# A change to a kernel

A Trainium2 kernel in raw Bass. Each change is traced through the code before it is run; then its result is given, and at the end why.

## The inputs

From the reference program:

~~~python
kernel_name = 'mk_recurrent_d1_jaxref_r4_06ed44'
~~~

The reference program's inputs, by name, type and shape:

~~~text
L0_attn_x: float32 [2, 4096, 256]
L0_attn_wq: float32 [256, 256]
L0_attn_bq: float32 [256]
L0_attn_wk: float32 [256, 256]
L0_attn_bk: float32 [256]
L0_attn_wv: float32 [256, 256]
L0_attn_bv: float32 [256]
L0_attn_wo: float32 [256, 256]
L0_attn_bo: float32 [256]
L0_attn_dw_w: float32 [256, 1, 3]
L0_attn_dw_b: float32 [256]
L0_attn_pw_w: float32 [192, 256]
L0_attn_pw_b: float32 [192]
L0_attn_rel_scale: float32 []
L0_ffn_Wr: float32 [8, 256]
L0_ffn_br: float32 [8]
L0_ffn_Wl1: float32 [8, 256, 1024]
L0_ffn_bl1: float32 [8, 1024]
L0_ffn_Wl2: float32 [8, 512, 256]
L0_ffn_bl2: float32 [8, 256]
L0_ffn_biases_N: float32 [8]
~~~

## The kernel

This version passes the check below. Parts that the changes do not touch are left out, as marked.

~~~python
from contextlib import ExitStack
import concourse.bass as bass
import numpy as np
from concourse import mybir
P = 128
F32 = mybir.dt.float32
BF16 = mybir.dt.bfloat16
I32 = mybir.dt.int32
U32 = mybir.dt.uint32
ACT = mybir.ActivationFunctionType
ALU = mybir.AluOpType
AX = mybir.AxisListType
ds = bass.ds
BATCH, SEQ, D = 2, 4096, 256
TOKENS = BATCH * SEQ
TILES = TOKENS // P
KC = D // P
HEADS, SAMPLES = 16, 12
DH = D // HEADS
HR = HEADS * SAMPLES
RHO, MAX_OFFSET = 2.0, 6.0
REACH = int(RHO + MAX_OFFSET)
LN_EPS = 1e-5
EXPERTS, HID, TOPK = 8, 512, 2
NB = 3
HC = HID // P
GROUP = 4
GTOK = GROUP * P
GROUPS_PER_SEQ = SEQ // GTOK
SLOT_PAIRS = TOKENS * TOPK // (2 * P) + EXPERTS - 1
PAIR = 2 * P
SLOTS = SLOT_PAIRS * PAIR
LOW = P
HIGH = SLOTS // LOW
LISTED = TOPK * TILES
COUNT_AT = 1
OPEN_AT = 6
# ... lines 38 to 43 stand in the diff
SPARE = PAIR
GSLOTS = 4
STEPS = TILES // GROUP
TH = GROUP * HEADS
PAIRS = TH * SAMPLES
NJ = 2 * REACH + 1
KNOTS = 2 * REACH
SCALE = float(DH) ** -0.5
HSLOTS = 4
LAG = 2
BLOCKS = 4
RB = SAMPLES // BLOCKS
BQ = BLOCKS * TH
BLOCK_KNOTS = KNOTS - BLOCKS
PARTS = 14
WBLOCKS = 2
WSUB = BLOCKS // WBLOCKS
W_KNOTS = KNOTS - WBLOCKS
HALF_PAIRS = PAIRS // 2
SUB = 32
SUBS = P // SUB
KEYS = SUB + 2 * REACH
BAND = HEADS * KEYS
ROWS = 2 * KEYS
HPAIRS = HEADS // 2
HALF = HPAIRS * DH
RG = P // (2 * DH)
SLOPES = P + 2 * REACH - 1
SKEYS = SUB + 2 * REACH - 1
S_ROW = SKEYS * HPAIRS
# ... lines 74 to 79 left out
W2_F, W1_F, HID_F = HC * EXPERTS * D, 2 * KC * 2 * HID, 4 * HC * PAIR
ACT_F, XS_F, YS_F = 2 * HC * PAIR, 2 * 2 * XROW, 2 * 2 * D
# ... lines 82 to 90 left out
PLACES = ("half products", "products", "half scores", "scores", "weights 0", "weights 1", "weights 2", "weights 3", "end")
# ... lines 92 to 117 left out
def front_block(nc, io, dram, keep):
    with ExitStack() as ctx:
        def sb(name, shape, dt=F32):
            return ctx.enter_context(nc.sbuf_tensor(name, shape, dt))
        def ps(name, shape, dt=F32):
            return ctx.enter_context(nc.psum_tensor(name, shape, dt))
        def sem(name):
            return keep["sems"].enter_context(nc.semaphore(name))
# ... lines 126 to 167 left out
        tile_row = sb("tile_row", [1, SLOT_PAIRS])
        tile_exp = sb("tile_exp", [1, SLOT_PAIRS])
# ... lines 170 to 272 left out
        def _(sp):
            def load_x(n):
                sp.dma_start(x_in(n), io["x"][rows_of(n), :].rearrange("(a p) c -> p a c", p=P)).then_inc(
# ... lines 276 to 286 left out
                sp.dma_start(bass.AP(dram["S"].tensor, (n * GROUP + a) * S_TILE, [[S_ROW, P], [4 * S_BLOCK, HALVES], [1, S_ROW]]),
                             Sx[:, a]).then_inc(sx_stored[a], 16)
# ... lines 289 to 307 left out
            sp.dma_start(bias_in[:, 0:D], io["b_l2"]).then_inc(bias_loaded, 16)
            sp.wait_ge(bias_zeroed, 1)
            sp.dma_start(bias_in[0:1, D:], io["b_o"][None, :]).then_inc(bias_loaded, 16)
            for n in range(STEPS):
# ... lines 312 to 316 left out
                if n == 1:
                    sp.dma_start(sel_bias[:], io["sel_bias"].partition_broadcast(P)).then_inc(weights_in, 16)
                    sp.dma_start(dw_w[:], io["dw_w"].rearrange("(k p) n -> p k n", p=P)).then_inc(weights_in, 16)
                    sp.dma_start(dw_b[:], io["dw_b"].rearrange("(k p) -> p k", p=P),
                                 allow_slow_non_contiguous=True).then_inc(weights_in, 16)
                    sp.dma_start(pw_w[:], io["pw_wT"].rearrange("(k p) n -> p k n", p=P)).then_inc(weights_in, 16)
                    sp.dma_start(pw_b[:], io["pw_b"].partition_broadcast(P)).then_inc(weights_in, 16)
# ... lines 324 to 338 left out
            for k in range(EARLY_W2, HC):
# ... lines 340 to 344 left out
        def _(pool):
# ... lines 346 to 350 left out
            for row, rows in ((0, REACH), (REACH + TOKENS, TAIL)):
                pool.dma_start(dram["v"][row:row + rows, :], zeros[0:rows, :]).then_inc(pads_set, 16)
            nc.gpsimd.memset(ones[:], 1.0).then_inc(consts, 1)
            pool.wait_ge(consts, 1)
            nc.gpsimd.affine_select(out=below[:], in_=ones[:], compare_op=ALU.is_gt, fill=0.0, base=0,
                                    pattern=[[1, P]], channel_multiplier=-1).then_inc(consts, 1)
            nc.gpsimd.iota(rows_i[:], pattern=[[-1, EXPERTS]], base=EXPERTS, channel_multiplier=0).then_inc(consts, 1)
            nc.gpsimd.iota(base_i[:], pattern=[[P, SEQ // P]], base=0, channel_multiplier=1).then_inc(consts, 1)
            nc.gpsimd.iota(keep["tile_exp"][:], pattern=[[PAIR, SLOT_PAIRS]], base=0, channel_multiplier=0).then_inc(consts, 1)
            nc.gpsimd.iota(head_i[:], pattern=[[0, 1]], base=0, channel_multiplier=1).then_inc(consts, 1)
            nc.gpsimd.iota(spare_i[:].rearrange("p (n s) -> p n s", s=2), pattern=[[0, HIGH // 2], [P, 2]], base=0,
                           channel_multiplier=1).then_inc(consts, 1)
            nc.gpsimd.iota(token_i[:].rearrange("p (k t) -> p k t", k=TOPK), pattern=[[0, TOPK], [P, TILES]], base=-TOKENS,
                           channel_multiplier=1).then_inc(consts, 1)
            pool.wait_ge(consts, CONSTS)
            pool.dma_start(dram["list"].rearrange("(p n) o -> p (n o)", p=P), spare_i[:]).then_inc(list_set, 16)
            pool.wait_ge(gates_ready, 1)
            for q in range(4):
                some = slice(q * TILES // 4, (q + 1) * TILES // 4)
                pool.dma_start(dram["xn"][0:TOKENS].rearrange("(t p) c -> p t c", p=P)[:, some, D:], scores[:, some]).then_inc(gates_stored, 16)
            pool.wait_ge(list_set, 16)
            pool.wait_ge(list_rows, 1)
            def scatter(some):
                for c in some:
                    nc.gpsimd.indirect_dma_start(
                        out=dram["list"], out_offset=bass.IndirectOffsetOnAxis(ap=list_row[:, c:c + 1], axis=0),
                        in_=token_i[:, c:c + 1], in_offset=None).then_inc(scattered, 16)
            def first_w1():
                pool.wait_ge(experts_known, 1)
                pool.wait_ge(s_done, EARLY_FROM * GROUP)
                for n in range(2):
                    e = pool.value_load(keep["tile_exp"][0:1, n:n + 1], min_val=0, max_val=EXPERTS - 1)
                    pool.dma_start(keep["w1"][:, 1 - n], io["w_l1"][ds(e, 1), :, :].rearrange("o (k p) n -> p (o k) n", p=P)).then_inc(
                        keep["w1_loaded"][n], 16)
            def clear_moe(q):
                pool.wait_ge(pos_ready, 3 * q + 3)
                some = slice(q * TILES // 4, (q + 1) * TILES // 4)
                pool.dma_start(dram["moe"][0:TOKENS].rearrange("(t p) c -> p t c", p=P)[:, some],
                               zeros[:, None, :].broadcast_to([P, TILES // 4, D])).then_inc(pads_set, 16)
            for q in range(4):
                scatter(range(q * LISTED // 4, min((q + 1) * LISTED // 4, LISTED - 8)))
                clear_moe(q)
                if q == 2:
                    first_w1()
            scatter(range(LISTED - 8, LISTED))
            pool.dma_start(dram["moe"][TOKENS:, :].rearrange("(s p) c -> p s c", p=P), zeros[:, None, :].broadcast_to([P, 2, D])).then_inc(pads_set, 16)
            pool.dma_start(dram["xn"][TOKENS:, 0:D].rearrange("(s p) c -> p s c", p=P), zeros[:, None, :].broadcast_to([P, 2, D])).then_inc(pads_set, 16)
            pool.dma_start(dram["xn"][TOKENS:, D:].rearrange("(s p) c -> p s c", p=P),
                           zeros[:, None, 0:EXPERTS].broadcast_to([P, 2, EXPERTS])).then_inc(pads_set, 16)
            pool.wait_ge(scattered, 16 * LISTED)
            pool.dma_start(spare_i[:], dram["list"].rearrange("(p n) o -> p (n o)", p=P)).then_inc(list_loaded, 16)
            pool.wait_ge(gates_stored, 16 * 4)
            pool.wait_ge(pads_set, 16 * 9)
            for u in range(2):
                pool.wait_ge(xn_stored[u], 16 * (STEPS // 2))
            pool.wait_ge(tokens_known, 1)
            for n in range(2):
                for s in range(2):
                    nc.gpsimd.indirect_dma_start(
                        out=keep["xs"][:, n, s], out_offset=None, in_=dram["xn"],
                        in_offset=bass.IndirectOffsetOnAxis(ap=keep["inv"][:, 2 * n + s:2 * n + s + 1], axis=0)).then_inc(
                            keep["xs_loaded"][n], 16)
        @block.scalar
        def _(act):
            act.dma_start(wvr[:], io["w_vrT"].rearrange("(k p) n -> p k n", p=P)).then_inc(weights_in, 16)
            act.dma_start(wqk[:, :, 0:D], io["w_qkT"].rearrange("(k p) n -> p k n", p=P)[:, :, 0:D]).then_inc(weights_in, 16)
            act.dma_start(wqk[:, :, D:], io["w_qkT"].rearrange("(k p) n -> p k n", p=P)[:, :, D:]).then_inc(weights_in, 16)
            act.dma_start(keep["rel"][:], io["rel_scale"].partition_broadcast(P)).then_inc(weights_in, 16)
            act.dma_start(keep["b1"][:], io["b_l1T"].rearrange("e p c -> p e c")).then_inc(weights_in, 16)
            act.dma_start(br_bc[:], io["b_r"].partition_broadcast(P)).then_inc(weights_in, 16)
            act.dma_start(bqk_col[:], io["b_qk"].rearrange("(k p) -> p k", p=P),
# ... lines 422 to 527 left out
        def _(pe):
# ... lines 529 to 537 left out
            def values(n):
# ... lines 539 to 541 left out
                for b in range(2):
                    if n > 0:
                        pe.wait_ge(v_ready, 2 * (n - 1) + b + 1)
                    for a in range(2 * b, 2 * b + 2):
                        for c in range(KC):
                            mm = nc.tensor.matmul(pS[:, a, 0:D + EXPERTS], qT[:, c, qcol(n) + a * P:qcol(n) + (a + 1) * P],
                                                  wvr[:, c], start=(c == 0), stop=(c == KC - 1))
                    mm.then_inc(vr_done, 1)
            def project(m, o):
                for c in range(KC):
# ... lines 552 to 555 left out
                    first = (1 - o) * D + c * P
                    for k in range(KC):
                        mm = nc.tensor.matmul(pQK[:, c], wqk[:, k, first:first + P], qT[:, k, qcol(m):qcol(m) + GTOK],
                                              start=(k == 0), stop=(k == KC - 1))
                    mm.then_inc(qk_done, 1)
            def head_scores(n, a):
# ... lines 562 to 569 left out
                for c in range(KC):
                    for s in range(SUBS):
                        col = (c * HALVES + s // 2) * SKEYS
                        key = kcol(n) - REACH + a * P + s * SUB
                        for g in range(RG):
                            rows = slice(2 * DH * g, 2 * DH * (g + 1))
                            mm = nc.tensor.matmul(pS[s % 2 * 2 * SUB:(s % 2 + 1) * 2 * SUB, g, col:col + SKEYS],
                                                  qm[rows, a // 2, c, a % 2 * SUBS + s].rearrange("p f r -> p (f r)"),
                                                  kT[rows, c, key:key + SKEYS], start=True, stop=True)
                mm.then_inc(s_done, 1)
            def offsets(n, h):
# ... lines 581 to 583 left out
                for a in range(2):
                    tok = (2 * h + a) * P
                    for c in range(KC):
                        mm = nc.tensor.matmul(pOff[:, a * HR:(a + 1) * HR], conv[:, n % 2, c, tok:tok + P], pw_w[:, c],
                                              start=(c == 0), stop=(c == KC - 1))
                mm.then_inc(off_done, 1)
# ... lines 590 to 631 left out
        def _(dve):
# ... lines 633 to 694 left out
            def positions(n):
                edges = sum(m % GROUPS_PER_SEQ in EDGES for m in range(n))
# ... lines 697 to 838 left out
def mix_block(nc, io, dram, keep):
    with ExitStack() as ctx:
        def sb(name, shape, dt=F32):
            return ctx.enter_context(nc.sbuf_tensor(name, shape, dt))
        def ps(name, shape, dt=F32):
            return ctx.enter_context(nc.psum_tensor(name, shape, dt))
        def sem(name):
            return keep["sems"].enter_context(nc.semaphore(name))
        UNIT_F, LATE_F = GROUP * D, 2 * SUBS * D
        assert W2_F == MOE_SLOTS * UNIT_F and W1_F == 2 * LATE_F and W1_AT + LATE_F + ROW_SLOTS * UNIT_F <= SHARED_F
        shared, w2, w1, xs = keep["shared"], keep["w2"], keep["w1"], keep["xs"]
        hid = shared[:, HID_AT:HID_AT + HID_F].rearrange("p (h c n) -> p h c n", h=HSLOTS, c=HC)
        act_a = shared[:, ACT_AT:ACT_AT + ACT_F].rearrange("p (u c n) -> p u c n", u=2, c=HC)
# ... lines 852 to 855 left out
        proj = shared[:, W1_AT + LATE_F:W1_AT + LATE_F + ROW_SLOTS * UNIT_F].rearrange("p (k a c) -> p k a c", k=ROW_SLOTS, a=GROUP)
        wo = sb("wo", [P, KC, D])
        bv = sb("bv", [P, KC])
        b1, rel_low, rel_fall, shift = keep["b1"], keep["rel_low"], keep["rel_fall"], keep["shift"]
        b1sel = sb("b1sel", [P, 2, 2 * HC])
        b2 = sb("b2", [NB, EXPERTS, D], BF16)
        bo = sb("bo", [NB, D], BF16)
        ones3 = sb("ones3", [NB, P], BF16)
        xsT = sb("xsT", [P, KC, PAIR])
        slope = keep["slope"][:].rearrange("p (g j h) -> p g j h", j=KNOTS, h=HPAIRS)
        bend = sb("bend", [P, NJ, TH])
        G = bend
        posn, pos = keep["posn"], keep["posw"]
        posT = sb("posT", [P, RB, BLOCKS, TH])
        parts = sb("parts", [P, PARTS, PAIRS])
        score = sb("score", [P, PAIRS])
        base = sb("base3", [P, BLOCKS, TH])
        last4 = sb("last4", [P, BLOCKS, TH])
        tail4 = sb("tail4", [P, BLOCKS, TH])
        offset = sb("offset", [P, BLOCKS, TH])
        prob = sb("prob", [P, PAIRS])
        pair_terms = parts[:].rearrange("p j (g s h) -> p (j g) s h", s=WSUB, h=HEADS)
        row_terms = parts[:].rearrange("p j (a r b s h) -> p (j a) r b s h", a=GROUP, r=RB, b=WBLOCKS, h=HEADS)[:, :, :, :, 0]
        sums = parts[:].rearrange("p j (a r b s h) -> p j a r b s h", a=GROUP, r=RB, b=WBLOCKS, h=HEADS)[:, :, :, 0, :, 0]
        gsel = sb("gsel", [P, GSLOTS, 2])
        smax = sb("smax", [P, TH])
        mass = sb("mass", [P, WBLOCKS, TH])
        gslope = sb("gslope", [P, KNOTS + 2, TH])
        wgt = sb("wgt", [P, GROUP, KEYS, HEADS])
# ... lines 885 to 890 stand in the diff
        pB = ps("pB", [P, HC, PAIR])
        pY = ps("pY", [P, 2, D])
        pBT = ps("pBT", [P, SUBS, P])
        pO = ps("pO", [P, 2, D])
        pT = [[pBT, pX[:].rearrange("p k (i n) -> p (k i) n", n=P)],
              [pA[:, 2 * c:2 * c + 2].rearrange("p k (i n) -> p (k i) n", n=P) for c in range(KC)]]
        pV = [pB[:, 2 * u] for u in range(2)]
        pJ = [pY[:, 0], pO[:, 0]]
        w1_loaded, w2_loaded, xs_loaded = keep["w1_loaded"], keep["w2_loaded"], keep["xs_loaded"]
        wo_loaded = sem("wo_loaded")
        consts = sem("mix_consts")
        go = sem("go3")
        b_loaded = sem("b_loaded")
        xsT_done = sem("xsT_done")
        xsT_ready = sem("xsT_ready")
        a_done = sem("a_done")
        b_done = sem("b_done")
        a_ready = sem("a_ready")
        b_ready = sem("b_ready")
        hid_ready = sem("hid_ready")
        y_done = sem("y_done")
        ys_ready = sem("ys_ready")
        ys_stored = [sem(f"ys_stored{u}") for u in range(2)]
        s_loaded = keep["s_loaded"]
        s_used = sem("s_used")
        ends_taken = sem("ends_taken")
        posT_ready = sem("posT_ready")
        posn_loaded = keep["posn_loaded"]
        pos_loaded = keep["pos_loaded"]
        scored = sem("scored")
        leaned = sem("leaned")
        shift_ready = sem("shift_ready")
        prob_ready = sem("prob_ready")
        w_ready = sem("w_ready")
        w_stored = sem("w_stored")
        zeroed = sem("zeroed")
        band_loaded = [sem(f"band_loaded{f}") for f in range(BAND_SLOTS)]
        v_loaded = [sem(f"v_loaded{f}") for f in range(BAND_SLOTS)]
        bt_done = sem("bt_done")
        bt_ready = sem("bt_ready")
        pv_done = sem("pv_done")
        outT_ready = sem("outT_ready")
        pj_done = sem("pj_done")
        pj_ready = sem("pj_ready")
        gate_taken = sem("gate_taken")
        moe_loaded = [sem(f"moe_loaded{k}") for k in range(MOE_SLOTS)]
        end_w_stored = sem("end_w_stored")
        end_pos_loaded = sem("end_pos_loaded")
        end_s_loaded = sem("end_s_loaded")
        end_posn_loaded = sem("end_posn_loaded")
        filled = sem("filled")
        moe_ready = sem("moe_ready")
        out_ready = sem("out_ready")
        out_stored = [sem(f"out_stored{u}") for u in range(ROW_SLOTS)]
# ... lines 945 to 950 stand in the diff
                eng.wait_ge(stored, count)
        def keys_of(n, e):
            return bass.AP(dram["v"].tensor, n * P * D + e * HALF, [[D, KEYS], [SUB * D, SUBS], [1, HALF]])
        def band_of(n, s):
            return bass.AP(dram["band"].tensor, (n * P + s) * BAND, [[BAND_SKEW, SUB], [1, BAND]])
        LAST = STEPS - 1
        CHAIN = 4 + 1 + 7 + 6 + 4 + 2
        BY_SP = STEPS - 4
        def slot_v(f):
            return v[:, f] if f < 2 else late_v[:, f - 2]
        def unit_rows(t, k):
            return t[k * GTOK:(k + 1) * GTOK, :].rearrange("(a p) c -> p a c", p=P)
        def pos_in(it):
            return dram["pos"][ds(it * GTOK, GTOK), :].rearrange("(a p) c -> p a c", p=P)
        @block.sync
        def _(sp):
            def load_slope(it):
                for to, rows in keep["slopes_in"](it):
                    sp.dma_start(to, rows).then_inc(s_loaded, 16)
                sp.dma_start(posn.rearrange("p (a c) -> p a c", a=GROUP), pos_in(it)).then_inc(posn_loaded, 16)
            def reload_slope(it):
                sp.wait_ge(s_used, it)
                sp.wait_ge(ends_taken, it)
                sp.wait_ge(posT_ready, it)
                load_slope(it)
            def load_pos(it):
                sp.dma_start(pos.rearrange("p (a c) -> p a c", a=GROUP), pos_in(it)).then_inc(pos_loaded, 16)
            def store_weights(group):
                sp.wait_ge(w_ready, group + 1)
                sp.dma_start(dram["band"][ds(group * GTOK, GTOK), :].rearrange("(a p) c -> p a c", p=P),
                             wgt[:].rearrange("p a k h -> p a (k h)")).then_inc(w_stored, 16)
            def fill_out(it):
                sp.dma_start(io["out"][ds(it * GTOK, GTOK), :].rearrange("(p a) c -> p (a c)", p=P),
                             io["x"][ds(it * GTOK, GTOK), :].rearrange("(p a) c -> p (a c)", p=P)).then_inc(filled, 16)
# ... lines 985 to 1001 left out
            reload_slope(1)
            sp.dma_start(wo[:], io["w_oT"].rearrange("(k p) n -> p k n", p=P)).then_inc(wo_loaded, 16)
            sp.dma_start(bo[:], dram["bias"][:, 0, D:]).then_inc(wo_loaded, 16)
            sp.dma_start(bv[:], io["b_v"].rearrange("(k p) -> p k", p=P), allow_slow_non_contiguous=True).then_inc(wo_loaded, 16)
            reload_slope(2)
            with sp.Fori(0, STEPS - BY_SP + 1) as it:
                store_weights(it)
                load_pos(it + 1)
                reload_slope(it + 3)
                fill_out(it)
                fill_out(it + BY_SP - 1)
            with sp.Fori(STEPS - BY_SP + 1, BY_SP - 1) as it:
                store_weights(it)
                load_pos(it + 1)
                reload_slope(it + 3)
                fill_out(it)
            for n in range(BAND_SLOTS):
                tile_in(n)
            store_weights(BY_SP - 1)
            load_pos(BY_SP)
            reload_slope(BY_SP + 2)
            for n in range(BAND_SLOTS, TILES):
                tile_in(n)
        @block.gpsimd
        def _(pool):
            def load_xs(n, u):
                for s in range(2):
                    nc.gpsimd.indirect_dma_start(
                        out=xs[:, u, s], out_offset=None, in_=dram["xn"],
                        in_offset=bass.IndirectOffsetOnAxis(ap=keep["inv"][:, 2 * n + s:2 * n + s + 1], axis=0)).then_inc(
# ... lines 1032 to 1040 stand in the diff
                    pool.wait_ge(ys_stored[1 - u], 32 * ((n + 1) // 2))
                pool.sem_inc(go, 1)
                for s in range(2):
                    nc.gpsimd.indirect_dma_start(
                        out=dram["moe"], out_offset=bass.IndirectOffsetOnAxis(ap=keep["inv"][:, 2 * n + s:2 * n + s + 1], axis=0),
# ... lines 1046 to 1055 stand in the diff
                    pool.sem_inc(go, 1)
                    load_xs(n + 2, u)
                if n >= LAG + 1:
                    take_y(n - LAG - 1, 1 - u)
# ... lines 1060 to 1065 stand in the diff
                pair_io(n, n % 2, first=False, left=SLOT_PAIRS - n)
            pool.wait_ge(b_done, SLOT_PAIRS - 1)
            pool.sem_inc(go, 1)
            nc.gpsimd.memset(late_v, 0.0).then_inc(zeroed, 1)
            pair_io(SLOT_PAIRS, SLOT_PAIRS % 2, left=0)
            def load_moe(k):
                if k >= MOE_SLOTS:
                    pool.wait_ge(out_ready, k - MOE_SLOTS + 1)
                    pool.sem_inc(go, 1)
                pool.dma_start(moe[:, k % MOE_SLOTS], unit_rows(dram["moe"], k)).then_inc(moe_loaded[k % MOE_SLOTS], 16)
            def store_unit(k):
                pool.wait_ge(out_ready, k + 1)
                pool.sem_inc(go, 1)
                pool.dma_start(unit_rows(io["out"], k), proj[:, k % ROW_SLOTS], accum_op=ALU.add).then_inc(out_stored[k % ROW_SLOTS], 16)
            def store_tile(t):
                pool.wait_ge(out_ready, LAST + t % GROUP + 1)
                pool.sem_inc(go, 1)
                pool.dma_start(io["out"][t * P:(t + 1) * P, :], proj[:, LAST % ROW_SLOTS, t % GROUP], accum_op=ALU.add).then_inc(
                    out_stored[LAST % ROW_SLOTS], 16)
            def store_weights(group):
                pool.wait_ge(w_ready, group + 1)
                pool.sem_inc(go, 1)
                pool.dma_start(dram["band"][group * GTOK:(group + 1) * GTOK, :].rearrange("(a p) c -> p a c", p=P),
                               wgt[:].rearrange("p a k h -> p a (k h)")).then_inc(end_w_stored, 16)
            def load_pos(it):
                pool.dma_start(pos.rearrange("p (a c) -> p a c", a=GROUP), pos_in(it)).then_inc(end_pos_loaded, 16)
            def reload_slope(it):
                pool.wait_ge(s_used, it)
                pool.wait_ge(ends_taken, it)
                pool.wait_ge(posT_ready, it)
# ... lines 1096 to 1099 left out
            for n in range(SLOT_PAIRS - LAG, SLOT_PAIRS):
                take_y(n, n % 2)
            for u in range(2):
                pool.wait_ge(ys_stored[u], 32 * ((SLOT_PAIRS + 1 - u) // 2))
# ... lines 1104 to 1130 left out
        def _(act):
            def evacuate_x(n):
                act.wait_ge(xsT_done, n + 1)
                nc.scalar.activation(xsT[:], pX[:], ACT.Identity).then_inc(xsT_ready, 1)
            def take_expert(n, u):
                e = act.value_load(keep["tile_exp"][0:1, ds(n, 1)], min_val=0, max_val=EXPERTS - 1)
                act.wait_ge(xsT_done, n + 1)
                if not (isinstance(n, int) and n < 2):
                    act.wait_ge(b_ready, n - 1)
                if not (isinstance(n, int) and n < GSLOTS):
                    act.wait_ge(ys_ready, n - GSLOTS + 1)
                nc.scalar.activation(b1sel[:, u].unsqueeze(1), b1[:, ds(e, 1)], ACT.Identity)
                nc.scalar.activation(gsel[:, n % GSLOTS], xs[:, u, :, ds(D + e, 1)], ACT.Identity).then_inc(gate_taken, 1)
            def silu(n, u, pair):
                act.wait_ge(gate_taken, n + 1)
                act.wait_ge(a_done, n + 1)
                if not (isinstance(n, int) and n < 2):
                    act.wait_ge(hid_ready, n - 1)
                for c in range(HC):
                    ins = nc.scalar.activation(act_a[:, u, c], pA[:, c], ACT.Silu, bias=b1sel[:, u, c:c + 1])
                ins.then_inc(a_ready, 1)
            def evacuate_b(n, h, u):
                act.wait_ge(b_done, n + 1)
                if not (isinstance(n, int) and n < HSLOTS):
                    act.wait_ge(y_done, n - HSLOTS + 1)
                for c in range(HC):
                    ins = nc.scalar.activation(hid[:, h, c], pB[:, c], ACT.Identity, bias=b1sel[:, u, HC + c:HC + c + 1])
                ins.then_inc(b_ready, 1)
            def evacuate_y(n, u, pair):
                act.wait_ge(y_done, n + 1)
                last = n == SLOT_PAIRS - 1
                if n >= 2 and not last:
                    act.wait_ge(ys_stored[u], 32 * pair)
# ... lines 1164 to 1168 left out
            def evacuate_band(t, c):
# ... lines 1170 to 1172 left out
                nc.scalar.activation(bandT[0:ROWS, t % 2, c * SUBS:(c + 1) * SUBS], pT[t % 2][c][0:ROWS], ACT.Identity).then_inc(bt_ready, 1)
# ... lines 1174 to 1185 left out
            def evacuate_proj(t):
                k = t // GROUP
                act.wait_ge(pj_done, t + 1)
                if k == ROW_SLOTS - 2 and t % GROUP == 0:
                    for u in range(2):
                        act.wait_ge(ys_stored[u], 32 * ((SLOT_PAIRS + 1 - u) // 2))
# ... lines 1192 to 1196 left out
            def prepare(it):
# ... lines 1198 to 1201 left out
                if not (isinstance(it, int) and it == 0):
# ... lines 1203 to 1219 left out
            def exponent(it):
                act.wait_ge(shift_ready, it + 1)
                if not (isinstance(it, int) and it == 0):
# ... lines 1223 to 1228 left out
            def period(n):
                u = n % 2
                silu(n, u, n // 2)
                evacuate_b(n, n % HSLOTS, u)
                if n + 1 < SLOT_PAIRS:
                    evacuate_x(n + 1)
                    take_expert(n + 1, 1 - u)
                if n >= LAG:
                    evacuate_y(n - LAG, u, n // 2 - 1)
# ... lines 1238 to 1242 left out
            for n in range(SLOT_PAIRS):
                period(n)
# ... lines 1245 to 1249 left out
            for t in range(2):
                evacuate_band(t, 0)
                evacuate_band(t, 1)
                n = SLOT_PAIRS - LAG + t
                evacuate_y(n, n % 2, n // 2)
            for t in range(TILES + 1):
                if t < TILES:
                    if t > 0 and t + 1 < TILES:
                        evacuate_band(t + 1, 0)
                        evacuate_band(t + 1, 1)
                    evacuate_out(t)
                if t + BAND_SLOTS < TILES:
                    load_v(t + BAND_SLOTS)
                if t > 0:
                    evacuate_proj(t - 1)
                if t in END_EXPONENT_AT:
                    exponent(BY_SP + END_EXPONENT_AT.index(t))
                if t in END_GATE_AT:
                    gate_unit(END_GATE_AT.index(t))
                if t in END_PREPARE_AT:
                    prepare(BY_SP + 2 + END_PREPARE_AT.index(t))
        @block.tensor
        def _(pe):
            eye = keep["ident"]
            def expert(n):
                return pe.value_load(keep["tile_exp"][0:1, ds(n, 1)], min_val=0, max_val=EXPERTS - 1)
            def transpose_x(n, u, pair):
                pe.wait_ge(xs_loaded[u], 32 * pair + 32)
                if not (isinstance(n, int) and n == 0):
                    pe.wait_ge(xsT_ready, n)
                for s in range(2):
# ... lines 1281 to 1290 stand in the diff
                for c in range(HC):
                    mm = nc.tensor.matmul(pY[:, s], hid[:, h, c, s * P:(s + 1) * P], w2[:, c, ds(e * D, D)],
                                          start=False, stop=(s == 1 and c == HC - 1))
                return mm
            def transpose_band(t, j, i):
                u = j % 2
                pe.wait_ge(band_loaded[j], 16 * SUBS * i + 16 * SUBS)
                for c in range(KC):
                    if not (isinstance(t, int) and t < 2):
                        pe.wait_ge(bt_ready, KC * t - 2 * KC + c + 1)
                    for s in range(SUBS):
                        q = c * SUBS + s
                        tr = nc.tensor.transpose(pT[u][c][0:ROWS, s], band[:, j].rearrange("p (m q) -> p q m", q=HPAIRS)[:, q], eye[:])
                    tr.then_inc(bt_done, 1)
            def times_v(t, j, i):
                u = j % 2
                pe.wait_ge(v_loaded[j], 32 * i + 32)
                pe.wait_ge(bt_ready, KC * t + KC)
                if not (isinstance(t, int) and t < 2):
                    pe.wait_ge(outT_ready, t - 1)
                for c in range(KC):
                    for s in range(SUBS):
                        for w in range(SUBS):
                            q = c * SUBS + w
                            col = c * P + s * SUB
                            mm = nc.tensor.matmul(pV[u][2 * DH * w:2 * DH * (w + 1), col:col + SUB],
                                                  slot_v(j)[0:ROWS, s].rearrange("p (j q) -> p q j", q=HPAIRS)[:, q],
                                                  bandT[0:ROWS, u, q, s:P:SUBS], start=True, stop=True)
                mm.then_inc(pv_done, 1)
            def project(t, u):
                pe.wait_ge(outT_ready, t + 1)
                if not (isinstance(t, int) and t < 2):
                    pe.wait_ge(pj_ready, t - 1)
                for c in range(KC):
                    nc.tensor.matmul(pJ[u], outT[:, u, c], wo[:, c], start=(c == 0), stop=False)
                nc.tensor.matmul(pJ[u], ones3[:], bo[:], start=False, stop=True).then_inc(pj_done, 1)
            def products(n, h, u):
                e = expert(n)
                pe.wait_ge(hid_ready, n + 1)
                if not (isinstance(n, int) and n == 0):
                    pe.wait_ge(ys_ready, n)
                nc.tensor.matmul(pY[:], ones3[:], b2[:, ds(e, 1)].broadcast_to([NB, 2, D]), start=True, stop=False)
# ... lines 1333 to 1367 stand in the diff
            for t in range(2):
                n = SLOT_PAIRS - LAG + t
                transpose_band(t, t, 0)
                products(n, n % HSLOTS, n % 2)
            pe.wait_ge(wo_loaded, 48)
            def four_tiles(i, first=False, last=False):
                for j in range(GROUP):
                    t = i * GROUP + j
                    if not (first and j == 0 or last and j == GROUP - 1):
                        transpose_band(t + 1, (j + 1) % GROUP, i + (j + 1) // GROUP)
                    times_v(t, j, i)
                    if first and j == 1:
                        pe.wait_ge(ys_ready, SLOT_PAIRS)
                    if not (first and j == 0):
                        project(t - 1, (j + 1) % 2)
            four_tiles(0, first=True)
            with pe.Fori(1, TILES // GROUP - 1) as i:
                four_tiles(i)
            four_tiles(TILES // GROUP - 1, last=True)
            project(TILES - 1, 1)
        @block.vector
        def _(dve):
            V = nc.vector
            V.memset(ones3[:], 1.0).then_inc(consts, 1)
            def gate_hidden(n, h):
                dve.wait_ge(a_ready, n + 1)
                dve.wait_ge(b_ready, n + 1)
                V.tensor_tensor(hid[:, h], hid[:, h], act_a[:, h % 2], ALU.mult).then_inc(hid_ready, 1)
            def by_sample(ap):
                return ap.rearrange("p (a x h) -> p a x h", a=GROUP, x=SAMPLES)
# ... lines 1398 to 1406 left out
            def products(it, some):
                if 0 in some:
                    dve.wait_ge(s_used, it + 1)
                    dve.wait_ge(posT_ready, it + 1)
                rows = bend[:].rearrange("p j t -> p (j t)")
                for i in some:
                    ins = V.scalar_tensor_tensor(in_rows(parts[:, i]), posT[:].rearrange("p r b t -> p r (b t)"),
                                                 float(i + 1 - REACH), each_row(rows[:, (i + 1) * TH:(i + 1) * TH + BQ]),
                                                 ALU.max, ALU.mult)
                return ins
            def scores(it, chain, also=None):
# ... lines 1418 to 1429 left out
                if not (isinstance(it, int) and it == 0):
# ... lines 1431 to 1460 left out
            def weigh(it, some):
                at = posn if it == LAST else pos
                if 0 in some:
# ... lines 1464 to 1469 left out
                for j in some:
# ... lines 1471 to 1494 left out
            def step(it, chain_at, gates=(), units=(), first=False, last=False):
# ... lines 1496 to 1501 left out
                if not first:
# ... lines 1503 to 1506 left out
                if not last:
                    products(it + 1, range(BLOCK_KNOTS // 2))
                also("half products")
                if not last:
                    chain(products(it + 1, range(BLOCK_KNOTS // 2, BLOCK_KNOTS)))
                also("products")
# ... lines 1513 to 1528 left out
                if not first:
                    dve.wait_ge(w_ready, it)
                chain(V.tensor_tensor(gslope[:, 1:KNOTS + 1], G[:, 1:], G[:, 0:KNOTS], ALU.subtract))
                if first:
# ... lines 1533 to 1547 left out
            opening(products(0, range(BLOCK_KNOTS)))
# ... lines 1549 to 1551 left out
            for it in range(STEPS):
                gates, units = {}, {}
                for place in GATES_AT[it] if it < len(GATES_AT) else ():
                    gates[PLACES[place]] = [(gated, gated % HSLOTS)]
                    gated += 1
                for place, some in UNITS_AT[max(it - BY_SP + 1, 0)].items():
                    units[PLACES[place]] = range(unit, unit + some)
                    unit += some
                step(it, it * CHAIN, gates=gates, units=units, first=it == 0, last=it == LAST)
            assert gated == SLOT_PAIRS
# ... lines 1562 to 1565 left out
def build(nc, io):
    dram = {
        "xn": nc.dram_tensor("xn_rows", [TOKENS + SPARE, XROW], F32).ap(),
        "S": nc.dram_tensor("S_rows", [TILES, S_TILE], F32).ap(),
        "v": nc.dram_tensor("v_rows", [VROWS, D], F32).ap(),
        "pos": nc.dram_tensor("pos_rows", [TOKENS, HR], F32).ap(),
        "moe": nc.dram_tensor("moe_rows", [TOKENS + SPARE, D], F32).ap(),
        "list": nc.dram_tensor("slot_list", [SLOTS, 1], I32).ap(),
        "bias": nc.dram_tensor("bias_parts", [NB, EXPERTS, 2 * D], BF16).ap(),
        "band": nc.dram_tensor("band_rows", [TOKENS, BAND], F32).ap(),
    }
    with ExitStack() as ctx:
        def sb(name, shape, dt=F32):
            return ctx.enter_context(nc.sbuf_tensor(name, shape, dt))
        keep = {
            "ident": sb("ident", [P, P]),
            "inv": sb("token_of", [P, HIGH], U32),
            "tile_exp": sb("tile_exp_i", [1, SLOT_PAIRS], I32),
            "slope": sb("slope", [P, GROUP * 2 * KNOTS * HPAIRS]),
            "pos": sb("pos_pair", [P, 2 * PAIRS]),
            "b1": sb("b1", [P, EXPERTS, 2 * HC]),
            "rel": sb("rel", [P, 1]),
            "rel_low": sb("rel_low", [P, 1]),
            "rel_fall": sb("rel_fall", [P, 1]),
            "shift": sb("shift", [P, BLOCKS]),
        }
        keep["posn"], keep["posw"] = keep["pos"][:, 0:PAIRS], keep["pos"][:, PAIRS:]
        for name in ("s_loaded", "posn_loaded", "pos_loaded"):
            keep[name] = ctx.enter_context(nc.semaphore(name))
        def slopes_in(it):
            return [(keep["slope"][q:P:SUBS].rearrange("p (a f jh) -> p f a jh", a=GROUP, f=2)[:, f],
                     bass.AP(dram["S"].tensor, it * GROUP * S_TILE + (q * 2 + f) * S_BLOCK,
                             [[S_PITCH, SUB], [S_TILE, GROUP], [1, KNOTS * HPAIRS]])) for q in range(SUBS) for f in range(2)]
        keep["slopes_in"] = slopes_in
        shared = keep["shared"] = sb("expert_mem", [P, SHARED_F])
        keep["w2"] = shared[:, 0:W2_F].rearrange("p (k n) -> p k n", k=HC)
# ... lines 1602 to 1609 stand in the diff
            eng.dma_start(keep["w2"][:, k].rearrange("p (e n) -> p e n", e=EXPERTS),
                          io["w_l2"].rearrange("e (k p) n -> k p e n", p=P)[k]).then_inc(keep["w2_loaded"], 16)
        keep["load_w2"] = load_w2
        keep["block"] = ctx.enter_context(nc.Block())
        with nc.sbuf_tensor("scores", [P, TILES, EXPERTS], F32) as scores, \
                nc.sbuf_tensor("qT", [P, KC, BATCH * (SEQ + 2)], F32) as qT:
            kT = shared[:, 0:KC * KT_PITCH].rearrange("p (c n) -> p c n", c=KC)
            keep.update(scores=scores, qT=qT, kT=kT)
            front_block(nc, io, dram, keep)
        mix_block(nc, io, dram, keep)
def kernel(**inputs):
    import concourse.bacc as bacc
    from concourse.bass_utils import run_bass_kernel_spmd
    a = {k: np.asarray(v) for k, v in inputs.items()}
    t = np.ascontiguousarray
    v_order = [(2 * q + f) * DH + d for f in range(2) for d in range(DH) for q in range(HPAIRS)]
    sample_order = [(2 * (h % HPAIRS) + h // HPAIRS) * SAMPLES + sample_at(x) for x in range(SAMPLES) for h in range(HEADS)]
    arrays = {
        "x": a["L0_attn_x"].reshape(TOKENS, D),
        "w_qkT": t(np.concatenate([a["L0_attn_wq"], a["L0_attn_wk"]], 0).T),
        "b_qk": np.concatenate([a["L0_attn_bq"], a["L0_attn_bk"]]),
        "w_vrT": t(np.concatenate([a["L0_attn_wv"][v_order], a["L0_ffn_Wr"]], 0).T),
        "b_v": a["L0_attn_bv"],
        "w_oT": t(a["L0_attn_wo"].T),
        "b_o": a["L0_attn_bo"],
        "dw_w": a["L0_attn_dw_w"].reshape(D, 3),
        "dw_b": a["L0_attn_dw_b"],
        "pw_wT": t(a["L0_attn_pw_w"][sample_order].T),
        "pw_b": a["L0_attn_pw_b"][sample_order],
        "rel_scale": a["L0_attn_rel_scale"].reshape(1),
        "b_r": a["L0_ffn_br"],
        "w_l1": a["L0_ffn_Wl1"],
        "b_l1T": t(a["L0_ffn_bl1"].reshape(EXPERTS, 2 * HC, P).transpose(0, 2, 1)),
# ... lines 1643 to 1647 left out
    io = {k: nc.dram_tensor(f"in_{k}", v.shape, F32, kind="ExternalInput").ap() for k, v in arrays.items()}
    io["out"] = nc.dram_tensor("out", (TOKENS, D), F32, kind="ExternalOutput").ap()
    build(nc, io)
    r = run_bass_kernel_spmd(nc, [{f"in_{k}": t(v) for k, v in arrays.items()}], core_ids=[0])
    return r.results[0]["out"].reshape(BATCH, SEQ, D)
~~~

## The check

Each version is built for the chip and then run in the instruction-level simulator with its race detector on. The run must end, and the outputs must be finite and agree with the reference within bounds. A version can fail by a data race, a semaphore race, a deadlock, NaN or inf, wrong values, a read of memory that it has not written, or a refusal by the build. The simulator fills memory that was never written with NaN and refuses most reads of bytes that still belong to an earlier tile. The race detector takes semaphore waits and drains, with what follows from them, as order. Queue order serves between TensorE's matmuls and transposes, except in the row-tile case below; on another engine it does not order a compute instruction's write after an earlier compute instruction's read, whatever the distance. It also counts as data races, when nothing orders them, two engines on one PSUM bank and 32-partition quadrant, reads included; two matmuls from different row tiles of one tiling mode into one bank and quadrant; and two Pool instructions in which different Q7 cores both read or both write the same 16 partitions, the cores being counted from each operand's start partition. A wait on an engine's compute instruction covers its earlier compute instructions. Most reads of SBUF or PSUM bytes last written under another tensor's name are refused, padding included.

## Change 1, to the kernel above

~~~diff
--- before.py
+++ after.py
@@ -38,6 +38,7 @@
 ROWS_AHEAD = 4
 BAND_SLOTS = 4
 MOE_SLOTS = 8
+W1_SLOTS = 3
 ROW_SLOTS = 10
 MOE_AHEAD = 6
 XROW = D + EXPERTS
@@ -885,6 +886,7 @@
         band = sb("band", [P, BAND_SLOTS, BAND])
         bandT = sb("bandT", [P, 2, HPAIRS, P])
         v = sb("vk", [P, 2, SUBS, D])
+        w1_slots = [w1[:, 1], w1[:, 0], bandT[:].rearrange("p u q n -> p (u q n)").rearrange("p (k n) -> p k n", k=KC)]
         outT = sb("outT", [P, 2, KC, P])
         pX = ps("pX", [P, KC, PAIR])
         pA = ps("pA", [P, HC, PAIR])
@@ -945,6 +947,10 @@
         chain_sem = sem("attn_chain")
         first_chain = sem("first_chain")
         block = keep["block"]
+        def w1_slot(n):
+            return n if n < 2 else (0, 2, 1)[(n - 2) % W1_SLOTS]
+        def w1_loads(n):
+            return sum(w1_slot(m) == w1_slot(n) for m in range(n + 1))
         def front_over(eng):
             eng.wait_ge(keep["front_pos_ready"], STEPS)
             for stored, count in keep["front_stored"]:
@@ -1032,9 +1038,9 @@
                             xs_loaded[u], 16)
             def expert(n):
                 return pool.value_load(keep["tile_exp"][0:1, ds(n, 1)], min_val=0, max_val=EXPERTS - 1)
-            def load_w1(n, u):
-                pool.dma_start(w1[:, 1 - u], io["w_l1"][ds(expert(n), 1), :, :].rearrange("o (k p) n -> p (o k) n", p=P)).then_inc(
-                    w1_loaded[u], 16)
+            def load_w1(n):
+                pool.dma_start(w1_slots[w1_slot(n)], io["w_l1"][ds(expert(n), 1), :, :].rearrange("o (k p) n -> p (o k) n", p=P)).then_inc(
+                    w1_loaded[w1_slot(n)], 16)
             def take_y(n, u):
                 pool.wait_ge(ys_ready, n + 1)
                 if n > 0:
@@ -1046,10 +1052,11 @@
                         in_=ys_last[:, s] if n == SLOT_PAIRS - 1 else ys[:, u, s], in_offset=None,
                         compute_op=ALU.add).then_inc(ys_stored[u], 16)
             def pair_io(n, u, first=False, left=SLOT_PAIRS):
-                if not first and left > 1:
+                ahead = n + 1 if n < LAG else n + 2
+                if not first and ahead < SLOT_PAIRS:
                     pool.wait_ge(b_done, n)
                     pool.sem_inc(go, 1)
-                    load_w1(n + 1, 1 - u)
+                    load_w1(ahead)
                 if left > 2:
                     pool.wait_ge(xsT_done, n + 1)
                     pool.wait_ge(gate_taken, n + 1)
@@ -1060,6 +1067,7 @@
             for n in range(LAG):
                 pair_io(n, n % 2, first=n == 0, left=SLOT_PAIRS - n)
             front_over(pool)
+            load_w1(LAG + 1)
             nc.gpsimd.memset(wgt[:], 0.0).then_inc(zeroed, 1)
             nc.gpsimd.memset(v[:], 0.0).then_inc(zeroed, 1)
             for n in range(LAG, SLOT_PAIRS):
@@ -1281,10 +1289,10 @@
                     for k in range(KC):
                         tr = nc.tensor.transpose(pX[:, k, s * P:(s + 1) * P], xs[:, u, s, k * P:(k + 1) * P], eye[:])
                 tr.then_inc(xsT_done, 1)
-            def times_w1(dst, u, o, some):
-                for c in some:
+            def times_w1(dst, n, o):
+                for c in range(HC):
                     for k in range(KC):
-                        mm = nc.tensor.matmul(dst[:, c], w1[:, 1 - u, k, o * HID + c * P:o * HID + (c + 1) * P], xsT[:, k],
+                        mm = nc.tensor.matmul(dst[:, c], w1_slots[w1_slot(n)][:, k, o * HID + c * P:o * HID + (c + 1) * P], xsT[:, k],
                                               start=(k == 0), stop=(k == KC - 1))
                 return mm
             def times_w2(e, h, u, s):
@@ -1333,35 +1341,30 @@
                 for s in range(2):
                     mm = times_w2(e, h, u, s)
                 mm.then_inc(y_done, 1)
-            def period(n, j, pair):
-                u = j % 2
-                first = isinstance(n, int) and n == 0
-                pe.wait_ge(w1_loaded[u], 16 * pair + 16)
+            def period(n):
+                u, pair = n % 2, n // 2
+                first = n == 0
+                pe.wait_ge(w1_loaded[w1_slot(n)], 16 * w1_loads(n))
                 pe.wait_ge(xsT_ready, n + 1)
                 if not first:
                     pe.wait_ge(a_ready, n)
-                times_w1(pA, u, 0, range(HC)).then_inc(a_done, 1)
+                times_w1(pA, n, 0).then_inc(a_done, 1)
                 if not first:
                     pe.wait_ge(b_ready, n)
-                times_w1(pB, u, 1, range(HC)).then_inc(b_done, 1)
-                if not (isinstance(n, int) and n == SLOT_PAIRS - 1):
+                times_w1(pB, n, 1).then_inc(b_done, 1)
+                if n < SLOT_PAIRS - 1:
                     transpose_x(n + 1, 1 - u, pair + u)
-                if not (isinstance(n, int) and n < LAG):
-                    products(n - LAG, (j - LAG) % HSLOTS, u)
+                if n >= LAG:
+                    products(n - LAG, (n - LAG) % HSLOTS, u)
             pe.wait_ge(keep["front_s_ready"], TILES)
             transpose_x(0, 0, 0)
             for n in range(LAG):
-                period(n, n, n // 2)
+                period(n)
             pe.wait_ge(consts, 1)
             pe.wait_ge(w2_loaded, 16 * HC)
             pe.wait_ge(b_loaded, 16)
-            for n in range(LAG, HSLOTS):
-                period(n, n, n // 2)
-            with pe.Fori(1, SLOT_PAIRS // HSLOTS) as i:
-                for j in range(HSLOTS):
-                    period(i * HSLOTS + j, j, i * 2 + j // 2)
-            for n in range(SLOT_PAIRS // HSLOTS * HSLOTS, SLOT_PAIRS):
-                period(n, n % HSLOTS, n // 2)
+            for n in range(LAG, SLOT_PAIRS):
+                period(n)
             pe.wait_ge(a_ready, SLOT_PAIRS)
             pe.wait_ge(b_ready, SLOT_PAIRS)
             pe.wait_ge(xsT_ready, SLOT_PAIRS)
@@ -1602,8 +1605,8 @@
         keep["w1"] = shared[:, W1_AT:W1_AT + W1_F].rearrange("p (u k n) -> p u k n", u=2, k=KC)
         keep["xs"] = shared[:, XS_AT:XS_AT + XS_F].rearrange("p (u s c) -> p u s c", u=2, s=2)
         assert TOKENS + 1 + 2 * REACH <= KT_PITCH and W1_F <= SEQ + 1 and XS_F <= 4 * GTOK * D // P - SX_SLOTS * (SUBS // 2) * S_ROW
-        for name in ("xs_loaded", "w1_loaded"):
-            keep[name] = [ctx.enter_context(nc.semaphore(f"{name}{u}")) for u in range(2)]
+        for name, many in (("xs_loaded", 2), ("w1_loaded", W1_SLOTS)):
+            keep[name] = [ctx.enter_context(nc.semaphore(f"{name}{u}")) for u in range(many)]
         keep["w2_loaded"] = ctx.enter_context(nc.semaphore("w2_loaded"))
         keep["sems"] = ctx
         def load_w2(eng, k):
~~~

### Trace

1. The diff, hunk by hunk.
- `W1_SLOTS = 3` is a new constant.
- `w1_slots` lists `w1[:, 1]`, `w1[:, 0]` and a flat view of `bandT`.
- `w1_slot(n)` and `w1_loads(n)` map a pair to its slot and to its load count.
- `load_w1(n)` on Pool writes `w1_slots[w1_slot(n)]` and increments `w1_loaded[w1_slot(n)]`.
- `pair_io` loads `ahead`, which is n+1 for n < 2 and n+2 otherwise. The guard becomes `ahead < SLOT_PAIRS`.
- One extra `load_w1(LAG + 1)` follows `front_over(pool)`.
- `times_w1` reads the slot by n, over all of `range(HC)`.
- The PE `period(n)` is fully unrolled, and the `pe.Fori` goes.
- `w1_loaded` becomes three semaphores and `xs_loaded` stays at two.

2. Sizes. SLOT_PAIRS = 8192·2/256 + 7 = 71. One expert's w1 is KC·2·HID = 2·1024 = 2048 floats per partition. `bandT` is [P, 2, 8, 128] = 2048 floats, and splitting by `k=KC` gives [P, 2, 1024], the same shape as `w1[:, u]`. Both are fp32 in SBUF and legal for a DMA write and for a TensorE moving or stationary read. No new tensor is allocated, so no space is added.

3. Slot map. n = 0, 1, 2, 3, 4, 5, 6, 7 gives 0, 1, 0, 2, 1, 0, 2, 1. The front's `first_w1` writes `keep["w1"][:, 1 - n]` with `w1_loaded[n]`: n=0 fills `w1[:, 1]` (slot 0) and n=1 fills `w1[:, 0]` (slot 1). These agree with the new list.

4. Is a slot overwritten while still read in the early and middle trips? `pair_io(1)` waits `b_done >= 1` and loads pair 2 into slot 0, last read by period 0. `pair_io(2)` waits 2 and loads pair 4 into slot 1, last read by period 1. `pair_io(3)` waits 3 and loads pair 5 into slot 0, read by period 2. At n=40 the wait is 40 and pair 42 goes to (0,2,1)[40%3=1] = slot 2, last read by pair 39, whose `b_done` is the 40th. In general the previous reader is n-1, and `b_done >= n` covers it. TensorE matmuls complete in program order, so the earlier `pA` matmuls are covered as well. The loads themselves are safe.

5. Do the counts match? Slot 0: pairs 0, 2, 5 give waits 16, 32, 48. Slot 1: pairs 1, 4, 7 give 16, 32, 48. Slot 2: pairs 3, 6 give 16, 32. Each slot's next load is issued only after `b_done` of the period that waited on the prior one, so no two loads of one semaphore are in flight together. A full multiple of 16 means all data landed, as the Trainium skill's DMA page says. No semaphore race arises here.

6. Does `bandT` carry front data when pair 3 is loaded? `load_w1(LAG + 1)` stands after `front_over(pool)`, which waits for `front_pos_ready` at STEPS and for the stores, the same gate that protects the memsets of `wgt` and `v`. Most of the front layout is left out, but the gate precedes the write. Every element of the slot is written by the DMA under the name `bandT` before period 3 reads it.

7. Does `bandT` get reused too early at the end? Its last w1 user is pair 69: (69-2)%3 = 1, slot 2. `evacuate_band` writes `bandT` on ScalarE for transposes that PE issues after period 70; the deciding wait lines 1170 to 1172 are left out. PE queue order places the tile transposes after period 69. Nothing printed contradicts a `bt_done` wait there.

8. Can Pool and PE block each other? PE period 3 needs the load after `front_over`; period 4 needs the load issued in `pair_io(2)` after `b_done >= 2`, which periods 0 and 1 supply. `take_y(n-3)` needs `ys_ready` at n-2, for which products of pair n-3 run in period n-1. Period n-1 needs the load of pair n-1, issued in `pair_io(n-3)`, already past. No cycle.

9. Unrolling. `period(n)` uses h = (n-2)%4, where the old loop used `(j - LAG) % HSLOTS` with j = n%4: the same value. For n=70, h=0 both ways. `transpose_x(n + 1, 1 - u, pair + u)`: n=5 gives pair 2+1=3, u=0, waiting for 32·3+32=128, the fourth load of xs slot 0 (pairs 0,2,4,6). Correct.

10. Tail of Pool. The last loads are `pair_io(67)`: pair 69, and `pair_io(68)`: pair 70 after `b_done >= 68`. Pairs 69 and 70 skip the wait. Pair 70's slot is (0,2,1)[(70-2)%3]. 68%3 = 2, so slot 1, which is `w1[:, 0]`, the lower half at `W1_AT .. W1_AT+2048`. Before the change pair 70 had u=0 and read `w1[:, 1 - u]` = `w1[:, 1]`, while pair 69 read `w1[:, 0]`.

11. Who else touches that half at the tail? After the loop stand `pool.wait_ge(b_done, SLOT_PAIRS - 1)` and `nc.gpsimd.memset(late_v, 0.0)`. The definition of `late_v` is left out, yet the printed lines place it: `W1_F == 2 * LATE_F`, `proj` starts at `W1_AT + LATE_F`, and LATE_F = 2·4·256 = 2048. The 2048 floats left in front of `proj` are `W1_AT .. W1_AT+LATE_F`, exactly `w1[:, 0]`. The wait for 70 suits the old layout too: it frees pair 69's half while period 70 still reads the other.

12. Is the memset ordered after period 70? `b_done >= 70` is met by periods 0 to 69; period 70's increment is the 71st. Before the memset Pool does `take_y(67, ...)`, waiting `ys_ready >= 68`; products(67) are in PE period 69, again before period 70. So nothing orders the memset against the `pA` and `pB` matmuls of period 70 reading `w1[:, 0]`. Nor does Pool wait for `w1_loaded[1]` of pair 70, a DMA writing the same bytes: only period 70 waits on it. A write against a read stands open.

13. Weighing. Slot arithmetic, counts and the `bandT` view hold. The tail fault holds on every schedule, since no wait covers period 70. Zeroed weights could also give wrong values for the last pair, but the unordered access is what the detector meets first. The forecast is a data race on `w1[:, 0]` between the `late_v` memset and pair 70's matmuls.

Verdict before the run: it fails with a data race (chance of passing: 5 in 100).

### Result

The version failed with a data race.

~~~text
RaceCondition: Single-core race (core 0)
WRITE(expert_mem) without proper synchronization with prior op READ(expert_mem) which is PE instruction #4579, but this WRITE is only synchronized with PE instructions through #4578.
Prior Instruction I-18441 :  PE Matmult wait:S[a_ready]>=70 out=[dt.float32@pA_set:[[1024, 128], [1, 256]]] in=[dt.float32@xsT_set:[[512, 128], [1, 256]], dt.float32@expert_mem_set+8224:[[20576, 128], [1, 128]]] start_tensor_calc=True stop_tensor_calc=False tile_size=(128, 128) tile_position=(0, 0) 
Current Instruction I-8709 :  PL Memset out=[dt.float32@expert_mem_set+8224:[[20576, 128], [1, 2048]]] mode=Const constant=0  update:S[zeroed]++1
~~~

## Trying a fix

Steps 10 to 12 found this fault: PE #4579, waiting `a_ready` >= 70, is period 70's first `pA` matmul; it reads `expert_mem_set+8224`, where Pool's 2048-float `late_v` memset starts. One repair orders that memset after period 70; raising Pool's `b_done` wait to 71 keeps all three slots.

~~~diff
--- before.py
+++ after.py
@@ -1073,5 +1073,5 @@
             for n in range(LAG, SLOT_PAIRS):
                 pair_io(n, n % 2, first=False, left=SLOT_PAIRS - n)
-            pool.wait_ge(b_done, SLOT_PAIRS - 1)
+            pool.wait_ge(b_done, SLOT_PAIRS)
             pool.sem_inc(go, 1)
             nc.gpsimd.memset(late_v, 0.0).then_inc(zeroed, 1)
~~~

The 71st `b_done` covers all matmuls of period 70, and through that period's `w1_loaded` wait also the load of pair 70. The new risk is a deadlock. Period 70 reaches that increment with gates up to pair 67, which `take_y(67)` already needed, so no cycle appears. What remains is a second fault in the tail, likely only if the left-out `evacuate_band` lines lack a `bt_done` wait. A pass is expected. Chance of passing: 88 in 100.

The patched version passed the check.

The run confirms that nothing else in the tail fails the check; the patched version was not run on a chip. The try said that the 71st `b_done` covers all matmuls of period 70. It covers the `pA` and `pB` matmuls, which read `w1`; products(68) follow it in the same period and do not read `w1`. The forecast of no cycle also rested on left-out lines, among them the order of the gates and the waits on `zeroed`; the run settles that in the simulator. The patch cures the fault and keeps the three slots. It gives up the overlap of the `late_v` memset with the `pA` and `pB` matmuls of period 70. Moving the memset below `pair_io(SLOT_PAIRS, ...)` would likely also do: `take_y(68)` waits for `ys_ready` >= 69, and products(68) follow those matmuls on PE. That rests on the left-out lines of `evacuate_y` and was not run.

## Why change 1 failed

A write on another engine must be ordered after the earlier reads of the same bytes, by a wait or a drain or by what follows from them; the message reports that this order reached only PE #4578. Before the change pair 70 read `w1[:, 1]` and pair 69 read `w1[:, 0]`, so a wait for 70 periods was enough to free the half that the memset clears.

The Trainium skill's architecture page calls unsynchronized concurrent access a real hazard, so a chip could zero weights still in use (not run).

The trace in hindsight. Steps 10 to 12 decided it, and for the memset against period 70's reads they hold. Step 11 derived the place of `late_v` from sizes, its definition being left out; the message confirms it. Step 7 rested on the unseen waits of `evacuate_band`, and step 6 on the unseen front layout; the patched version keeps slot 2 in `bandT`, so in the simulator both doubts close. Step 12 also named the memset against pair 70's load, a write against a write. The message does not report it. In the patched version it is ordered: period 70 waits for that load, and the memset waits for period 70's `b_done`. Step 8's `pair_io(n-3)` does not hold for n = 3 and n = 4: those loads stand in `pair_io(1)` and after `front_over(pool)`. Both are still issued earlier, so its conclusion stands.

To carry over. When the number or the order of the slots in a rotation of buffers changes, recompute which slot the last trips use, and check every later reuse of that memory whose wait count assumed the old slot map.
